# A change to a kernel

A Trainium2 kernel in raw Bass. Each change is traced through the code before it is run; then its result is given, and at the end why.

## The inputs

From the reference program:

~~~python
kernel_name = 'mk_hybrid_d1_jaxref_r8_972ff3'
~~~

The reference program's inputs, by name, type and shape:

~~~text
L0_attn_a_query: float32 [4, 512, 128]
L0_attn_a_W_qkv: float32 [384, 128]
L0_attn_a_b_qkv: float32 [384]
L0_attn_a_W_out: float32 [128, 128]
L0_attn_a_b_out: float32 [128]
L0_attn_a_weight_q: float32 [16, 3, 8]
L0_attn_a_weight_v: float32 [16, 3, 8]
L0_attn_b_Wq: float32 [128, 128]
L0_attn_b_bq: float32 [128]
L0_attn_b_Wk: float32 [128, 128]
L0_attn_b_bk: float32 [128]
L0_attn_b_Wv: float32 [128, 128]
L0_attn_b_bv: float32 [128]
L0_attn_b_Wo: float32 [128, 128]
L0_attn_b_bo: float32 [128]
L0_attn_b_Ws: float32 [16, 128]
L0_attn_b_bs: float32 [16]
L0_ffn_Wg: float32 [128, 8]
L0_ffn_W1: float32 [8, 128, 256]
L0_ffn_W2: float32 [8, 256, 128]
~~~

## The kernel

This version passes the check below. Parts that the changes do not touch are left out, as marked.

~~~python
from contextlib import ExitStack
import concourse.bass as bass
from concourse import mybir
F32 = mybir.dt.float32
F16 = mybir.dt.float16
BF16 = mybir.dt.bfloat16
ALU = mybir.AluOpType
ACT = mybir.ActivationFunctionType
AX_X = mybir.AxisListType.X
P = 128
B, L, D = 4, 512, 128
T = L // P
H, DH = 16, 8
GROUPS, HG = 4, 4
E, HID = 8, 256
HALVES = HID // P
N_GLOBAL = 64
K_TOP = L // 4
ROUNDS = K_TOP // 8
SLOT = 32
LN_EPS = 1e-5
SCALE = float(1.0 / (DH ** 0.5))
TAKEN = -3.0e38
OFF = -1.0e30
SHIFT = 24
LOCAL, GLOBAL, TOP = range(3)
BANDS = [(0, 16, 0), (16, 32, 1), (32, 64, 2), (64, 128, None)]
UNITS_Q = HG * (T + 2)
UNITS = HG * T + HG + HG // 2
ROWS = T + 2
PT_RING = 8
NG = B * GROUPS
class Steps:
    def __init__(self, eng, sem):
        self.eng, self.sem, self.n = eng, sem, 0
    def link(self, ins):
        self.n += 1
        ins.then_inc(self.sem, 1)
        self.eng.wait_ge(self.sem, self.n)
def key_range(t):
    return max(t - 1, 0), min(t + 1, T - 1) + 1
def q_units(r):
    return range(UNITS_Q * r // (T + 1), UNITS_Q * (r + 1) // (T + 1)) if r <= T else range(0)
def row_of(unit):
    g, u = divmod(unit, UNITS)
    return g * ROWS + min(u // HG, T + 1)
def shared_bank_uses():
    order = [("qk", 0), ("kv", 0), ("qk", 1), ("kv", 1), ("again", 0)]
    for g in range(NG):
        for r in range(ROWS):
            if g and r < 3:
                order.append(("norm", g - 1, r))
            order += [("tail", g // GROUPS - 1, k) for k in tail_at(g, r)]
        order += [("qk", g + 2)] * (g + 2 < NG) + [("again", g + 1)] * (g + 1 < NG) + [("kv", g + 2)] * (g + 2 < NG)
    order += [("norm", NG - 1, n) for n in range(3)] + [("tail", B - 1, k) for k in range(4)]
    uses = {}
    for u in order:
        uses[u] = len(uses)
    return uses
def tail_at(g, r):
    if g < GROUPS or r < T or g % GROUPS > 1:
        return ()
    return (2 * (g % GROUPS) + r - T,)
def build(nc, x, w_qv, w_out, haar, haar_inv, chan, rows, w_gate, w1, w2, w_qkv, w_s, w_o,
          ident, band_q, band_k, tri, iota, tie, kshift, out):
    ctx = ExitStack()
    with ctx:
        def sb(name, shape, dt=F32):
            return ctx.enter_context(nc.sbuf_tensor(name, shape, dt))
        def sem(name):
            return ctx.enter_context(nc.semaphore(name))
        WQV = sb("WQV", [P, 2 * D])
        WOUT = sb("WOUT", [P, D])
        HAAR = sb("HAAR", [P, P])
        HINV = sb("HINV", [P, P])
        CHAN = sb("CHAN", [P, 10])
        ROW = sb("ROW", [P, 5 * D])
        WG = sb("WG", [P, E])
        W1 = sb("W1", [P, E, HID])
        W2 = sb("W2", [P, E, HALVES, D])
        WQKV = sb("WQKV", [P, 3 * D])
        WS = sb("WS", [P, SLOT])
        WO = sb("WO", [P, D])
        IDENT = sb("IDENT", [P, P])
        BANDQ = sb("BANDQ", [P, 3 * P])
        BANDK = sb("BANDK", [P, 2, P], BF16)
# ... lines 87 to 89 left out
        IDB = sb("IDB", [P, P], BF16)
        IDH = sb("IDH", [P, P], F16)
        TRI = sb("TRI", [P, 2, P], BF16)
        IOTA = sb("IOTA", [P, P], BF16)
        TIE = sb("TIE", [P, E, E])
        KSH = sb("KSH", [P, 3])
        WPROD = sb("WPROD", [P, 3])
        BQV = sb("BQV", [P, 2])
        HALF = sb("HALF", [P, T])
        X = sb("X", [P, B * T, D])
        XNT_ALL = sb("XNT_ALL", [P, B * L])
        COMB = sb("COMB", [P, B * T, E])
        QKV = sb("QKV", [P, B * T, 3 * D])
        VG = sb("VG", [P, B, D])
        POS = sb("POS", [P, T, P])
        STAT = {n: sb(f"STAT_{n}", [P, T, 6]) for n in "agct"}
        MV = {n: sb(f"MV_{n}", [P, T, 2]) for n in "agct"}
        VE = {n: sb(f"VE_{n}", [P, T]) for n in "agct"}
        RSTD = {n: sb(f"RSTD_{n}", [P, T]) for n in "agct"}
        XN = {n: sb(f"XN_{n}", [P, T, D]) for n in "agct"}
        XB = [sb(f"XB{n}", [P, T, D]) for n in range(2)]
        HXT = sb("HXT", [P, L])
        QS = sb("QS", [P, L])
        VS = sb("VS", [P, L])
        PR = sb("PR", [P, L])
        CS = sb("CS", [P, L])
        GM = sb("GM", [P, T])
        GL = sb("GL", [P, T, E])
        GE = sb("GE", [P, T, E])
        GP = sb("GP", [P, T, E])
        GT = sb("GT", [P, T, E, E])
        GQ = sb("GQ", [P, T, E, E])
        GR = sb("GR", [P, T, E])
        RELU = [sb(f"RELU{n}", [P, L]) for n in range(4)]
        HID_T = [sb(f"HID{n}", [P, HALVES, L]) for n in range(2)]
        SC = sb("SC", [P, L])
        SW = sb("SW", [P, L])
        M8 = sb("M8", [P, 8])
        SEL = sb("SEL", [P, T, P], BF16)
        QST = [sb(f"QST{n}", [P, T, H, SLOT], F16) for n in range(2)]
        KST = [sb(f"KST{n}", [P, T, H, SLOT], F16) for n in range(2)]
        V32 = [sb(f"V32{n}", [P, T, H, SLOT]) for n in range(2)]
        VR = sb("VR", [P, T, H, DH])
        V3 = [sb(f"V3{n}", [P, T, H, 3, DH], BF16) for n in range(2)]
        VG2 = [sb(f"VG2{n}", [P, H // 2, SLOT]) for n in range(2)]
        OH = [sb(f"OH{n}", [P, HG, T, P], BF16) for n in range(2)]
        QT1 = [sb(f"QT1{n}", [P, L], F16) for n in range(2)]
        QT2 = sb("QT2", [P, L], F16)
        KT = [sb(f"KT{n}", [P, L], F16) for n in range(2)]
        KG = [sb(f"KG{n}", [P, N_GLOBAL], F16) for n in range(2)]
        KS = [sb(f"KS{n}", [P, K_TOP], F16) for n in range(2)]
        VSEL = [sb(f"VSEL{n}", [P, HG, SLOT]) for n in range(2)]
        MX = [sb(f"MX{n}", [P, T, HG]) for n in range(2)]
        JUNK = [sb(f"JUNK{n}", [P, 3 * P]) for n in range(2)]
        PT = [sb(f"PT{n}", [P, L]) for n in range(PT_RING)]
        OS = [sb(f"OS{n}", [P, L]) for n in range(3)]
        RD = sb("RD", [P, 3, T, HG])
        NRM = [sb(f"NRM{n}", [P, T, HG, DH]) for n in range(3)]
        AT = sb("AT", [P, T, D])
        ATT = CS
        BANK = [ctx.enter_context(nc.psum_tensor(f"BANK{n}", [P, 512], F32)) for n in range(8)]
        UP_BANK, DOWN_BANK = BANK[0:2], BANK[2:4]
        A_BANK, C_BANK = BANK[4:7], BANK[7]
        OUT_BANK = BANK[0:3]
        P2_BANK = BANK[3:5]
        P1_BANK = BANK[5:7]
        MISC = BANK[7]
        MISC16 = MISC[:, :].bitcast(F16)
        names = """first_in rest_in bias_ready consts_ready zeros_ready
            a_mv a_rstd a_xn a_haar a_haar_s a_qv a_qv_s a_prod a_coef a_coef_s a_back a_xb a_x1
            g_mv g_rstd g_xn g_t g_t_s g_logit g_sub g_exp g_comb
            c_mv c_rstd c_xn c_t c_t_s c_qkv c_stored
            sel_score sel_score_s sel_mask sel_t sel_t_s sel_pos sel_done
            stack stack_v onehot onehot_dve p1_done max_done max_all
            misc_full misc_free p2_done exp_done pv_done out_s att_done
            t_xb t_mv t_rstd t_xn t_exp t_comb stored dve_step pool_step""".split()
        S = {n: sem(n) for n in names}
        F = [{n: sem(f"ffn{f}_{n}") for n in ("up", "relu", "square", "square_act", "down", "acc")}
             for f in range(2)]
        USES = shared_bank_uses()
        def full(*use):
            return USES[use] + 1
        def free(*use):
            return USES[use]
        def seq(b):
            return slice(b * T, (b + 1) * T)
        def cols(b, t=None):
            return slice(b * L, (b + 1) * L) if t is None else slice(b * L + t * P, b * L + (t + 1) * P)
        def c_bank(c, t):
            return C_BANK if c < B - 1 else BANK[t]
        def heads(x):
            return x.rearrange("p t (h d) -> p t h d", h=H)
        block = ctx.enter_context(nc.Block())
        @block.sync
        def _(sp):
            for b in range(B):
                sp.dma_start(X[:, seq(b), :], x[:, seq(b), :]).then_inc(S["first_in"], 16)
                if b == 0:
                    for dst, src in ((HAAR[:, :], haar), (WQV[:, :], w_qv),
                                     (CHAN[:, :], chan), (ROW[:, :], rows), (WOUT[:, :], w_out),
                                     (HINV[:, :], haar_inv), (IDENT[:, :], ident), (WG[:, :], w_gate),
                                     (TIE[:, :, :], tie)):
                        sp.dma_start(dst, src).then_inc(S["first_in"], 16)
            for dst, src in ((W1[:, :, :], w1), (W2[:, :, :, :], w2), (WQKV[:, :], w_qkv),
                             (BANDK32[:, :], band_k), (TRI32[:, :], tri), (IOTA32[:, :], iota),
                             (WS[:, :], w_s), (WO[:, :], w_o), (BANDQ[:, :], band_q),
                             (KSH[:, :], kshift)):
                sp.dma_start(dst, src).then_inc(S["rest_in"], 16)
            for b in range(B):
                sp.wait_ge(F[1]["acc"], b * E + E)
                sp.dma_start(out[:, seq(b), :], X[:, seq(b), :]).then_inc(S["stored"], 16)
            sp.wait_ge(S["stored"], 16 * B)
        @block.gpsimd
        def _(pool):
            steps = Steps(pool, S["pool_step"])
            link = steps.link
            def rstd(n, b):
                pool.wait_ge(S[n + "_mv"], b + 1)
                link(nc.gpsimd.tensor_scalar(VE[n][:, :], MV[n][:, :, 1], LN_EPS, None, ALU.add))
                nc.gpsimd.tensor_tensor(RSTD[n][:, :], VE[n][:, :], HALF[:, :], ALU.pow).then_inc(S[n + "_rstd"], 1)
            def with_bias(b, row):
                bias = ROW[:, row * D:(row + 1) * D].unsqueeze(1).to_broadcast([P, T, D])
                return nc.gpsimd.tensor_tensor(XB[b % 2][:, :, :], X[:, seq(b), :], bias, ALU.add)
            def stacks(b):
                qst, kst = QST[b % 2], KST[b % 2]
                q, k = heads(QKV[:, seq(b), 0:D]), heads(QKV[:, seq(b), D:2 * D])
                nc.gpsimd.tensor_copy(qst[:, :, :, 0:DH], q)
                nc.gpsimd.tensor_copy(kst[:, :, :, 0:DH], k)
                nc.gpsimd.tensor_copy(qst[:, :, :, DH:2 * DH], q)
                link(nc.gpsimd.tensor_copy(kst[:, :, :, 2 * DH:3 * DH], k))
                nc.gpsimd.tensor_tensor(qst[:, :, :, 2 * DH:3 * DH], q, qst[:, :, :, 0:DH], ALU.subtract)
                nc.gpsimd.tensor_tensor(kst[:, :, :, DH:2 * DH], k, kst[:, :, :, 0:DH], ALU.subtract).then_inc(S["stack"], 1)
            def values(b):
                if b >= 2:
                    pool.wait_ge(S["pv_done"], (b - 1) * GROUPS * ROWS)
                with_bias(b, 4).then_inc(S["t_xb"], 1)
                v32, v3, vg2 = V32[b % 2], V3[b % 2], VG2[b % 2]
                v = heads(QKV[:, seq(b), 2 * D:3 * D])
                nc.gpsimd.tensor_copy(v32[:, :, :, 0:DH], v)
                link(nc.gpsimd.tensor_copy(v3[:, :, :, 0, :], v))
                link(nc.gpsimd.tensor_tensor(VR[:, :, :, :], v, v3[:, :, :, 0, :], ALU.subtract))
                link(nc.gpsimd.tensor_copy(v3[:, :, :, 1, :], VR[:, :, :, :]))
                nc.gpsimd.tensor_tensor(v3[:, :, :, 2, :], VR[:, :, :, :], v3[:, :, :, 1, :], ALU.subtract)
                even = QKV[0:64, b * T, 2 * D:3 * D].rearrange("p (m two d) -> p m two d", two=2, d=DH)[:, :, 0, :]
                odd = VG[64:128, b, :].rearrange("p (m two d) -> p m two d", two=2, d=DH)[:, :, 1, :]
                link(nc.gpsimd.tensor_copy(vg2[0:64, :, 0:DH], even))
                nc.gpsimd.tensor_copy(vg2[64:128, :, DH + 1:2 * DH + 1], odd).then_inc(S["stack_v"], 1)
                pool.wait_ge(S["stack_v"], b + 1)
            def onehot(g):
                if g >= 2:
                    pool.wait_ge(S["misc_full"], full("kv", g - 2))
                for i in range(HG):
                    c = g // GROUPS * SLOT + g % GROUPS * HG + i
                    for t in range(T):
                        last = nc.gpsimd.tensor_scalar(OH[g % 2][:, i, t, :], IOTA[:, :], POS[:, t, c:c + 1], None, ALU.is_equal)
                last.then_inc(S["onehot"], 1)
            def attended(g):
                pool.wait_ge(S["misc_free"], free("norm", g, 2) + 1)
                link(nc.gpsimd.tensor_tensor(NRM[0][:, :, :, :], NRM[0][:, :, :, :], NRM[1][:, :, :, :], ALU.add))
                c = g % GROUPS * HG * DH
                o = AT[:, :, c:c + HG * DH].rearrange("p t (i d) -> p t i d", i=HG)
                nc.gpsimd.tensor_tensor(o, NRM[0][:, :, :, :], NRM[2][:, :, :, :], ALU.add).then_inc(S["att_done"], 1)
            link(nc.gpsimd.memset(HALF[:, :], -0.5))
            rstd("a", 0)
            pool.wait_ge(S["first_in"], 16 * 13)
            with_bias(0, 0).then_inc(S["a_xb"], 1)
            rstd("g", 0)
# ... lines 257 to 260 left out
            for v32, vsel, vg2 in zip(V32, VSEL, VG2):
# ... lines 262 to 264 left out
                link(nc.gpsimd.memset(vg2[64:128, :, 2 * DH + 1:2 * DH + 2], 1.0))
            pool.wait_ge(S["rest_in"], 160)
            nc.gpsimd.tensor_copy(BANDK[:, :, :], BANDK32[:, :].rearrange("p (s i) -> p s i", s=2))
            nc.gpsimd.tensor_copy(TRI[:, :, :], TRI32[:, :].rearrange("p (s i) -> p s i", s=2))
            nc.gpsimd.tensor_copy(IOTA[:, :], IOTA32[:, :])
            nc.gpsimd.tensor_copy(IDB[:, :], IDENT[:, :])
            nc.gpsimd.tensor_copy(IDH[:, :], IDENT[:, :]).then_inc(S["consts_ready"], 1)
            pool.wait_ge(S["consts_ready"], 1)
            for b in range(B):
                if b + 1 < B:
                    with_bias(b + 1, 0).then_inc(S["a_xb"], 1)
                if b:
                    rstd("c", b - 1)
                if b + 1 < B:
                    rstd("g", b + 1)
                if b + 2 < B:
                    rstd("a", b + 2)
            rstd("c", B - 1)
            pool.wait_ge(S["c_stored"], B * (T + 1))
            stacks(0)
            values(0)
            pool.wait_ge(S["sel_done"], 1)
            onehot(1)
            onehot(2)
            for g in range(NG):
                b = g // GROUPS
                if g % GROUPS == 1 and b:
                    rstd("t", b - 1)
                if g + 3 < NG:
                    onehot(g + 3)
                if g:
                    attended(g - 1)
                if g % GROUPS == 1 and b + 1 < B:
                    values(b + 1)
            attended(NG - 1)
            rstd("t", B - 1)
        @block.scalar
        def _(act):
            def a_step(s, a):
                if s == 0:
                    act.wait_ge(S["a_haar"], a + 1)
                    nc.scalar.copy(HXT[:, :], A_BANK[0][:, :]).then_inc(S["a_haar_s"], 1)
                elif s == 1:
                    for n, dst in enumerate((QS, VS)):
                        act.wait_ge(S["a_qv"], 2 * a + n + 1)
                        src = A_BANK[1 + n][:, :].rearrange("p (t c) -> p t c", t=T)
                        dv = dst[:, :].rearrange("p (t c) -> p t c", t=T)
# ... lines 312 to 314 left out
                elif s == 2:
                    act.wait_ge(S["a_coef"], a + 1)
                    nc.scalar.copy(CS[:, :], A_BANK[0][:, :]).then_inc(S["a_coef_s"], 1)
                elif s == 5:
                    act.wait_ge(S["g_t"], a + 1)
                    nc.scalar.copy(XNT_ALL[:, cols(a)], A_BANK[2][:, :]).then_inc(S["g_t_s"], 1)
                elif s == 6:
                    act.wait_ge(S["g_sub"], a + 1)
                    nc.scalar.activation(GE[:, :, :], GL[:, :, :], ACT.Exp).then_inc(S["g_exp"], 1)
            def c_step(s, c):
                if s == 2:
                    act.wait_ge(S["c_t"], c + 1)
                    nc.scalar.copy(XNT_ALL[:, cols(c)], C_BANK[:, :]).then_inc(S["c_t_s"], 1)
            def tail(b, k):
                if k == 0:
                    act.wait_ge(S["misc_full"], full("tail", b, 0))
                    nc.scalar.activation(ATT[:, :], MISC[:, :], ACT.Copy, scale=1.0 / 3.0).then_inc(S["misc_free"], 1)
                elif k == 2:
                    act.wait_ge(S["misc_full"], full("tail", b, 2))
                    nc.scalar.copy(XNT_ALL[:, cols(b)], MISC[:, :]).then_inc(S["misc_free"], 1)
            def t_exp(b):
                act.wait_ge(S["misc_free"], free("tail", b, 3) + 1)
                nc.scalar.activation(GE[:, :, :], GL[:, :, :], ACT.Exp).then_inc(S["t_exp"], 1)
            def ffn(f, b, beside):
                s = F[f]
                def hidden(e):
                    for hh in range(HALVES):
                        u = (b * E + e) * HALVES + hh
                        act.wait_ge(s["up"], u + 1)
                        if e >= 2:
                            act.wait_ge(s["square_act" if hh else "square"], b * E + e - 1)
                        nc.scalar.activation(RELU[u % 4][:, :], UP_BANK[hh][:, :], ACT.Relu).then_inc(s["relu"], 1)
                    if e >= 2:
                        act.wait_ge(s["down"], b * E + e - 1)
                    act.wait_ge(s["relu"], u + 1)
                    nc.scalar.activation(HID_T[e % 2][:, 1, :], RELU[u % 4][:, :], ACT.Square).then_inc(s["square_act"], 1)
                hidden(0)
                for e in range(E):
                    if e + 1 < E:
                        hidden(e + 1)
                    beside(e)
            act.wait_ge(S["bias_ready"], 1)
            for s in range(7):
                a_step(s, 0)
            for b in range(B):
                def beside(e):
                    if b + 1 < B:
                        a_step(e, b + 1)
                    if b:
                        c_step(e, b - 1)
                ffn(0, b, beside)
            c_step(2, B - 1)
            act.wait_ge(S["sel_score"], 1)
            nc.scalar.activation(SC[:, :], BANK[5][:, :], ACT.Identity, bias=CHAN[:, 8:9]).then_inc(S["sel_score_s"], 1)
            def transposed_qk(g):
                act.wait_ge(S["misc_full"], full("qk", g))
                nc.scalar.copy(QT1[g % 2][:, :], MISC16[:, 0:L])
                nc.scalar.activation(KT[g % 2][:, :], MISC16[:, L:2 * L], ACT.Identity, bias=KSH[:, LOCAL:LOCAL + 1])
                nc.scalar.activation(KG[g % 2][:, :], MISC16[:, L:L + N_GLOBAL], ACT.Identity,
                                     bias=KSH[:, GLOBAL:GLOBAL + 1]).then_inc(S["misc_free"], 1)
            def transposed_again(g):
                act.wait_ge(S["misc_full"], full("again", g))
                nc.scalar.copy(QT2[:, :], MISC16[:, 0:L]).then_inc(S["misc_free"], 1)
            def probabilities(g, r):
                for n in range(HG // 2 if r == T + 1 else HG):
                    u = g * UNITS + r * HG + n
                    act.wait_ge(S["p2_done"], u + 1)
                    if u >= PT_RING:
                        act.wait_ge(S["pv_done"], row_of(u - PT_RING) + 1)
                    lo, hi = key_range(r) if r < T else (0, T)
                    w = (hi - lo) * P
                    nc.scalar.activation(PT[u % PT_RING][:, 0:w], P2_BANK[u % 2][:, 0:w], ACT.Exp,
                                         scale=SCALE).then_inc(S["exp_done"], 1)
            def outputs(g, n):
                act.wait_ge(S["pv_done"], g * ROWS + (T, T + 1, T + 2)[n])
                if g:
                    act.wait_ge(S["misc_full"], full("norm", g - 1, n))
                r = 64 if n == 2 else P
                nc.scalar.copy(OS[n][0:r, :], OUT_BANK[n][0:r, :]).then_inc(S["out_s"], 1)
# ... lines 394 to 413 left out
                def beside(e):
                    if b == 0 and e in (1, 4):
                        tail(B - 1, 0 if e == 1 else 2)
                    if b == 0 and e == 5:
                        t_exp(B - 1)
                ffn(1, b, beside)
        @block.vector
        def _(dve):
            steps = Steps(dve, S["dve_step"])
            link = steps.link
            def stats(n, b):
                for t in range(T):
                    last = nc.vector.bn_stats(STAT[n][:, t, :], X[:, b * T + t, :])
                link(last)
                for t in range(T):
                    last = nc.vector.bn_aggr(MV[n][:, t, :], STAT[n][:, t, :])
                last.then_inc(S[n + "_mv"], 1)
            def normalize(n, b):
                dve.wait_ge(S[n + "_rstd"], b + 1)
                for t in range(T):
                    last = nc.vector.tensor_scalar(XN[n][:, t, :], X[:, b * T + t, :], MV[n][:, t, 0:1],
                                                   RSTD[n][:, t:t + 1], ALU.subtract, ALU.mult)
                last.then_inc(S[n + "_xn"], 1)
            def gate_differences(logits, done):
                link(nc.vector.reduce_max(GM[:, :], logits, AX_X))
                nc.vector.tensor_tensor(GL[:, :, :], logits, GM[:, :].unsqueeze(2).to_broadcast([P, T, E]),
                                        ALU.subtract).then_inc(done, 1)
            def gate(n, b):
                dve.wait_ge(S[n + "_exp"], b + 1)
# ... lines 443 to 459 left out
            def a_step(s, a):
# ... lines 461 to 470 left out
                elif s == 3:
                    dve.wait_ge(S["a_back"], a + 1)
                    dve.wait_ge(S["a_xb"], a + 1)
                    nc.vector.tensor_tensor(X[:, seq(a), :], A_BANK[1][:, :].rearrange("p (t d) -> p t d", t=T),
                                            XB[a % 2][:, :, :], ALU.add).then_inc(S["a_x1"], 1)
                    dve.wait_ge(S["a_x1"], a + 1)
                    stats("g", a)
# ... lines 478 to 484 left out
            def c_step(s, c):
                if s == 0:
                    dve.wait_ge(F[0]["acc"], (c + 1) * E)
                    stats("c", c)
                elif s == 1:
                    normalize("c", c)
                elif 3 <= s < 3 + T:
                    t = s - 3
                    dve.wait_ge(S["c_qkv"], c * (T + 1) + (t + 1))
                    nc.vector.tensor_tensor(QKV[:, c * T + t, :], c_bank(c, t)[:, 0:3 * D], ROW[:, D:4 * D],
                                            ALU.add).then_inc(S["c_stored"], 1)
                elif s == 3 + T:
                    dve.wait_ge(S["c_qkv"], (c + 1) * (T + 1))
                    nc.vector.tensor_tensor(VG[64:128, c, :], c_bank(c, T)[64:128, 0:D], ROW[64:128, 3 * D:4 * D],
                                            ALU.add).then_inc(S["c_stored"], 1)
            def tail(b, k):
                if k == 1:
                    dve.wait_ge(S["misc_full"], full("tail", b, 1))
                    dve.wait_ge(S["t_xb"], b + 1)
                    nc.vector.tensor_tensor(X[:, seq(b), :], MISC[:, :].rearrange("p (t d) -> p t d", t=T), XB[b % 2][:, :, :],
                                            ALU.add).then_inc(S["misc_free"], 1)
                    dve.wait_ge(S["misc_free"], free("tail", b, 1) + 1)
                    stats("t", b)
                elif k == 2:
# ... lines 509 to 514 left out
            def ffn(f, b, beside):
                s = F[f]
                def square(e):
                    dve.wait_ge(s["relu"], (b * E + e) * HALVES + 1)
                    if e >= 2:
                        dve.wait_ge(s["down"], b * E + (e - 1))
                    r = RELU[(b * E + e) * HALVES % 4]
                    nc.vector.tensor_tensor(HID_T[e % 2][:, 0, :], r[:, :], r[:, :], ALU.mult).then_inc(s["square"], 1)
                square(0)
                for e in range(E):
                    if e + 1 < E:
                        square(e + 1)
                    dve.wait_ge(s["down"], b * E + (e + 1))
                    dve.wait_ge(s["acc"], b * E + e)
                    for t in range(T):
                        xt = X[:, b * T + t, :]
                        last = nc.vector.scalar_tensor_tensor(out=xt, in0=DOWN_BANK[e % 2][:, t * P:(t + 1) * P],
                                                              scalar=COMB[:, b * T + t, e:e + 1], in1=xt,
                                                              op0=ALU.mult, op1=ALU.add)
                    last.then_inc(s["acc"], 1)
                    beside(e)
            dve.wait_ge(S["first_in"], 16 * 13)
            stats("a", 0)
            nc.vector.tensor_tensor(WPROD[:, :], CHAN[:, 0:3], CHAN[:, 3:6], ALU.mult)
            nc.vector.tensor_scalar(BQV[:, :], CHAN[:, 6:8], float(8 ** 0.5), None, ALU.mult).then_inc(S["bias_ready"], 1)
            dve.wait_ge(S["bias_ready"], 1)
            normalize("a", 0)
# ... lines 542 to 545 left out
                def beside(e):
                    if b + 1 < B:
                        a_step(e, b + 1)
                        if e == 7:
                            dve.wait_ge(S["g_comb"], b + 2)
                    if b:
                        c_step(e, b - 1)
                    if b + 2 < B and e == 5:
                        stats("a", b + 2)
                    if b + 2 < B and e == 6:
                        normalize("a", b + 2)
# ... lines 557 to 563 left out
            for n in range(ROUNDS):
# ... lines 565 to 567 left out
                if n == 2:
                    for s in range(3, 4 + T):
                        c_step(s, B - 1)
            nc.vector.tensor_scalar(SC[:, :], SW[:, :], TAKEN, None, ALU.is_equal).then_inc(S["sel_mask"], 1)
            dve.wait_ge(S["sel_t"], 1)
            nc.vector.tensor_copy(SEL[:, :, :], BANK[1][:, :].rearrange("p (t s) -> p t s", t=T)).then_inc(S["sel_t_s"], 1)
# ... lines 574 to 577 left out
            dve.wait_ge(S["consts_ready"], 1)
            for i in range(HG):
                for t in range(T):
                    last = nc.vector.tensor_scalar(OH[0][:, i, t, :], IOTA[:, :], POS[:, t, i:i + 1], None, ALU.is_equal)
            last.then_inc(S["onehot_dve"], 1)
            def stacks(b):
                qst, kst = QST[b % 2], KST[b % 2]
                q, k = heads(QKV[:, seq(b), 0:D]), heads(QKV[:, seq(b), D:2 * D])
                if b >= 2:
                    nc.vector.memset(qst[:, :, :, SHIFT:SHIFT + 3], 0.0)
                nc.vector.tensor_copy(qst[:, :, :, 0:DH], q)
                nc.vector.tensor_copy(kst[:, :, :, 0:DH], k)
                nc.vector.tensor_copy(qst[:, :, :, DH:2 * DH], q)
                link(nc.vector.tensor_copy(kst[:, :, :, 2 * DH:3 * DH], k))
                nc.vector.tensor_tensor(qst[:, :, :, 2 * DH:3 * DH], q, qst[:, :, :, 0:DH], ALU.subtract)
                nc.vector.tensor_tensor(kst[:, :, :, DH:2 * DH], k, kst[:, :, :, 0:DH], ALU.subtract).then_inc(S["stack"], 1)
            def gathered_kv(g):
                dve.wait_ge(S["misc_full"], full("kv", g))
                nc.vector.tensor_scalar(KS[g % 2][:, :], MISC[:, 0:K_TOP], KSH[:, TOP:TOP + 1], None, ALU.add)
                nc.vector.reduce_sum(VSEL[g % 2][:, :, 0:DH],
                                     MISC[:, K_TOP:K_TOP + HG * 3 * DH].rearrange("p (i s d) -> p i d s", i=HG, s=3),
                                     AX_X).then_inc(S["misc_free"], 1)
            def maximum(g, w):
                i, t = divmod(w, T + 2)
                v = g * UNITS_Q + w
                qst, h = QST[g // GROUPS % 2], g % GROUPS * HG + i
                dve.wait_ge(S["p1_done"], v + 1)
                if t < T:
                    lo, hi = key_range(t)
                    n, off = (hi - lo) * P, (lo - t + 1) * P
                    if v >= 2:
                        dve.wait_ge(S["max_done"], v - 1)
                    nc.vector.tensor_tensor_reduce(
                        out=JUNK[v % 2][:, 0:n], in0=P1_BANK[v % 2][:, 0:n], in1=BANDQ[:, off:off + n],
                        scale=1.0, scalar=OFF, op0=ALU.add, op1=ALU.max,
                        accum_out=MX[g % 2][:, t, i:i + 1]).then_inc(S["max_done"], 1)
                elif t == T:
                    nc.vector.reduce_max(qst[:, :, h, SHIFT + TOP], P1_BANK[v % 2][:, :].rearrange("p (t s) -> p t s", t=T),
                                         AX_X).then_inc(S["max_done"], 1)
                else:
                    nc.vector.reduce_max(qst[:, :, h, SHIFT + GLOBAL],
                                         P1_BANK[v % 2][:, 0:T * N_GLOBAL].rearrange("p (t s) -> p t s", t=T),
                                         AX_X).then_inc(S["max_done"], 1)
            def maxima_in(g):
                dve.wait_ge(S["max_done"], (g + 1) * UNITS_Q)
                c = g % GROUPS * HG
                nc.vector.tensor_copy(QST[g // GROUPS % 2][:, :, c:c + HG, SHIFT + LOCAL], MX[g % 2][:, :, :]).then_inc(S["max_all"], 1)
            def divide(g, n):
                dve.wait_ge(S["misc_full"], full("norm", g, n))
# ... lines 627 to 634 left out
                else:
# ... lines 636 to 641 left out
                    for a in range(2):
                        last = nc.vector.tensor_tensor(o[:, :, :, a, :], w[:, :, :, a, 0:DH],
                                                       rd[:, :, :, a].unsqueeze(3).to_broadcast([P, T, 2, DH]), ALU.mult)
                last.then_inc(S["misc_free"], 1)
            for g in range(2):
                gathered_kv(g)
# ... lines 648 to 673 left out
                def beside(e):
                    if b == 0:
                        k = {2: 1, 3: 2, 5: 3, 6: 4}.get(e)
                        if k:
                            tail(B - 1, k)
# ... lines 679 to 684 left out
        def _(pe):
            mm = nc.tensor.matmul
            def transposes(dst, src):
                for t in range(T):
                    last = nc.tensor.transpose(dst[:, t * P:(t + 1) * P], src[:, t, :], IDENT[:, :])
                return last
            def gating(dst, b):
                for t in range(T):
                    last = mm(dst[:, t * E:(t + 1) * E], XNT_ALL[:, cols(b, t)], WG[:, :], start=True, stop=True)
                return last
            def a_step(s, a):
# ... lines 696 to 701 left out
                elif s == 1:
                    pe.wait_ge(S["a_haar_s"], a + 1)
                    for n in range(2):
                        mm(A_BANK[1 + n][:, :], WQV[:, n * D:(n + 1) * D], HXT[:, :], start=True, stop=True).then_inc(S["a_qv"], 1)
                elif s == 2:
                    pe.wait_ge(S["a_prod"], a + 1)
# ... lines 708 to 710 left out
                elif s == 3:
                    pe.wait_ge(S["a_coef_s"], a + 1)
                    mm(A_BANK[1][:, :], HINV[:, :], CS[:, :], start=True, stop=True).then_inc(S["a_back"], 1)
                elif s == 5:
                    pe.wait_ge(S["g_xn"], a + 1)
# ... lines 716 to 736 left out
            def tail(b, k):
                pe.wait_ge(S["misc_free"], free("tail", b, k))
                if k == 0:
                    pe.wait_ge(S["att_done"], (b + 1) * GROUPS)
# ... lines 741 to 750 left out
            def ffn(f, b, beside):
                s = F[f]
                def up(e):
                    for hh in range(HALVES):
                        u = (b * E + e) * HALVES + hh
                        if u >= 2:
                            pe.wait_ge(s["relu"], u - 1)
                        mm(UP_BANK[hh][:, :], W1[:, e, hh * P:(hh + 1) * P], XNT_ALL[:, cols(b)],
                           start=True, stop=True).then_inc(s["up"], 1)
                up(0)
                for e in range(E):
# ... lines 762 to 766 left out
                    if b * E + e >= 2:
                        pe.wait_ge(s["acc"], b * E + e - 1)
                    for t in range(T):
                        for hh in range(HALVES):
# ... lines 771 to 779 left out
                def beside(e):
                    if b + 1 < B:
                        a_step(e, b + 1)
                    if b:
                        c_step(e, b - 1)
# ... lines 785 to 788 left out
            last.then_inc(S["sel_score"], 1)
            pe.wait_ge(F[0]["acc"], B * E)
            for s in range(3, 4 + T):
                c_step(s, B - 1)
# ... lines 793 to 804 left out
            def transpose_stack(dst, src, g):
                c = g % GROUPS * HG
                for t in range(T):
                    last = nc.tensor.transpose(dst[:, t * P:(t + 1) * P], src[:, t, c:c + HG, :].rearrange("p h c -> p (h c)"),
                                               IDH[:, :])
                return last
            def transpose_qk(g):
                pe.wait_ge(S["stack"], g // GROUPS + 1)
                pe.wait_ge(S["misc_free"], free("qk", g))
                transpose_stack(MISC16[:, 0:L], QST[g // GROUPS % 2], g)
                transpose_stack(MISC16[:, L:2 * L], KST[g // GROUPS % 2], g).then_inc(S["misc_full"], 1)
            def transpose_again(g):
                pe.wait_ge(S["max_all"], g + 1)
                pe.wait_ge(S["misc_free"], free("again", g))
                transpose_stack(MISC16[:, 0:L], QST[g // GROUPS % 2], g).then_inc(S["misc_full"], 1)
            def gather_kv(g):
                pe.wait_ge(S["stack_v"], g // GROUPS + 1)
                if g == 0:
                    pe.wait_ge(S["onehot_dve"], 1)
                else:
                    pe.wait_ge(S["onehot"], g)
                pe.wait_ge(S["misc_free"], free("kv", g))
                par, c = g // GROUPS % 2, g % GROUPS * HG
                for t in range(T):
                    for i in range(HG):
                        mm(MISC[32 * i:32 * i + 32, 0:K_TOP], KST[par][:, t, c + i, :], OH[g % 2][:, i, t, :],
                           start=(t == 0), stop=(t == T - 1))
                for i in range(HG):
                    for t in range(T):
                        last = mm(MISC[:, K_TOP + i * 24:K_TOP + (i + 1) * 24], OH[g % 2][:, i, t, :],
                                  V3[par][:, t, c + i, :, :].rearrange("p s d -> p (s d)"), start=(t == 0), stop=(t == T - 1))
                last.then_inc(S["misc_full"], 1)
            def p1(g, w):
                i, t = divmod(w, T + 2)
                v = g * UNITS_Q + w
                r = slice(32 * i, 32 * i + 32)
                if v >= 2:
                    pe.wait_ge(S["max_done"], v - 1)
                bank = P1_BANK[v % 2]
                q = QT1[g % 2]
                if t < T:
                    lo, hi = key_range(t)
                    last = mm(bank[:, 0:(hi - lo) * P], q[r, t * P:(t + 1) * P], KT[g % 2][r, lo * P:hi * P], start=True, stop=True)
                else:
                    k, n = (KS[g % 2], K_TOP) if t == T else (KG[g % 2], N_GLOBAL)
                    for s in range(T):
                        last = mm(bank[:, s * n:(s + 1) * n], q[r, s * P:(s + 1) * P], k[r, :], start=True, stop=True)
                last.then_inc(S["p1_done"], 1)
            def p2(g, r, n):
                u = g * UNITS + r * HG + n
                bank = P2_BANK[u % 2]
                if u >= 2:
                    pe.wait_ge(S["exp_done"], u - 1)
                rows = slice(32 * n, 32 * n + 32)
                if r < T:
                    lo, hi = key_range(r)
                    first = True
                    for side, q in ((0, r - 1), (1, r + 1)):
                        if lo <= q < hi:
                            mm(bank[:, (q - lo) * P:(q - lo + 1) * P], IDB[:, :], BANDK[:, side, :],
                               start=first, stop=False, skip_group_check=True)
                            first = False
                    last = mm(bank[:, 0:(hi - lo) * P], KT[g % 2][rows, r * P:(r + 1) * P], QT2[rows, lo * P:hi * P],
                              start=False, stop=True, skip_group_check=True)
                elif r == T:
                    last = mm(bank[:, :], KS[g % 2][rows, :], QT2[rows, :], start=True, stop=True)
                else:
                    for a in range(2):
                        rows = slice(32 * (2 * n + a), 32 * (2 * n + a) + 32)
                        last = mm(bank[64 * a:64 * a + 64, :], KG[g % 2][rows, :], QT2[rows, :], start=True, stop=True)
                last.then_inc(S["p2_done"], 1)
            def pv(g, r):
                count = HG // 2 if r == T + 1 else HG
                u = g * UNITS + r * HG
                pe.wait_ge(S["exp_done"], u + count)
                if r in (0, T, T + 1) and g:
                    pe.wait_ge(S["out_s"], 3 * (g - 1) + max(r - T + 1, 0) + 1)
                par = g // GROUPS % 2
                for n in range(count):
                    pt = PT[(u + n) % PT_RING]
                    h = g % GROUPS * HG + n
                    if r < T:
                        lo, hi = key_range(r)
                        last = mm(OUT_BANK[0][32 * n:32 * n + 32, lo * P:hi * P], V32[par][:, r, h, :], pt[:, 0:(hi - lo) * P],
                                  start=(r == 0), stop=(r == T - 1), skip_group_check=True)
                    elif r == T:
                        last = mm(OUT_BANK[1][32 * n:32 * n + 32, :], VSEL[g % 2][:, n, :], pt[:, :], start=True, stop=True)
                    else:
                        last = mm(OUT_BANK[2][32 * n:32 * n + 32, :], VG2[par][:, g % GROUPS * HG // 2 + n, :], pt[:, :],
                                  start=True, stop=True)
                last.then_inc(S["pv_done"], 1)
            def norm(g, n):
                pe.wait_ge(S["out_s"], 3 * g + n + 1)
                pe.wait_ge(S["misc_free"], free("norm", g, n))
                r = 64 if n == 2 else P
                for t in range(T):
                    last = nc.tensor.transpose(MISC[:, t * r:(t + 1) * r], OS[n][0:r, t * P:(t + 1) * P], IDENT[0:r, 0:r])
                last.then_inc(S["misc_full"], 1)
            pe.wait_ge(S["sel_done"], 1)
            for g in range(2):
                transpose_qk(g)
                gather_kv(g)
            pe.wait_ge(S["misc_free"], free("qk", 1))
            for w in range(UNITS_Q):
                p1(0, w)
            transpose_again(0)
            pe.wait_ge(S["misc_free"], free("again", 0) + 1)
            for g in range(NG):
                for r in range(ROWS):
                    count = HG // 2 if r == T + 1 else HG
                    beside = q_units(r) if g + 1 < NG else ()
                    for n in range(count):
                        if r == 0 and n == 0 and g:
                            pe.wait_ge(S["misc_free"], free("again", g) + 1)
                        p2(g, r, n)
                        for w in beside[len(beside) * n // count:len(beside) * (n + 1) // count]:
# ... lines 921 to 936 left out
            for b in range(B):
                def beside(e):
                    if b == 0:
                        k = {1: 0, 2: 1, 4: 2, 5: 3}.get(e)
                        if k is not None:
                            tail(B - 1, k)
                if b == B - 1:
                    pe.wait_ge(S["misc_free"], free("tail", B - 1, 3) + 1)
                ffn(1, b, beside)
def kernel(**inputs):
# ... lines 947 to 950 left out
    A, M, W = "L0_attn_a_", "L0_attn_b_", "L0_ffn_"
    f32 = np.float32
    def per_channel(w):
        return w.transpose(0, 2, 1).reshape(D, -1)
# ... lines 955 to 968 left out
    for level, first in ((3, 0), (3, 16), (2, 32), (1, 64)):
# ... lines 970 to 996 left out
    args = {n: nc.dram_tensor(n, v.shape, mybir.dt.from_np(v.dtype), kind="ExternalInput").ap()
            for n, v in arrays.items()}
    out = nc.dram_tensor("out", (B * L, D), F32, kind="ExternalOutput").ap()
# ... lines 1000 to 1004 left out
~~~

## The check

Each version is built for the chip and then run in the instruction-level simulator with its race detector on. The run must end, and the outputs must be finite and agree with the reference within bounds. A version can fail by a data race, a semaphore race, a deadlock, NaN or inf, wrong values, a read of memory that it has not written, or a refusal by the build. The simulator fills memory that was never written with NaN and refuses most reads of bytes that still belong to an earlier tile.

## Change 1, to the kernel above

~~~diff
--- before.py
+++ after.py
@@ -20,6 +20,8 @@
 SLOT = 32
 LN_EPS = 1e-5
 SCALE = float(1.0 / (DH ** 0.5))
+KW = L + N_GLOBAL + K_TOP
+KG0, KS0 = L, L + N_GLOBAL
 TAKEN = -3.0e38
 OFF = -1.0e30
 SHIFT = 24
@@ -135,9 +137,9 @@
         OH = [sb(f"OH{n}", [P, HG, T, P], BF16) for n in range(2)]
         QT1 = [sb(f"QT1{n}", [P, L], F16) for n in range(2)]
         QT2 = sb("QT2", [P, L], F16)
-        KT = [sb(f"KT{n}", [P, L], F16) for n in range(2)]
-        KG = [sb(f"KG{n}", [P, N_GLOBAL], F16) for n in range(2)]
-        KS = [sb(f"KS{n}", [P, K_TOP], F16) for n in range(2)]
+        KALL = [sb(f"KALL{n}", [P, KW], F16) for n in range(2)]
+        KZ = [[r[:, :].bitcast(F16) for r in RELU],
+              [HID_T[i // 2][:, i % 2, :].bitcast(F16) for i in range(HG)]]
         VSEL = [sb(f"VSEL{n}", [P, HG, SLOT]) for n in range(2)]
         MX = [sb(f"MX{n}", [P, T, HG]) for n in range(2)]
         JUNK = [sb(f"JUNK{n}", [P, 3 * P]) for n in range(2)]
@@ -160,7 +162,7 @@
             g_mv g_rstd g_xn g_t g_t_s g_logit g_sub g_exp g_comb
             c_mv c_rstd c_xn c_t c_t_s c_qkv c_stored
             sel_score sel_score_s sel_mask sel_t sel_t_s sel_pos sel_done
-            stack stack_v onehot onehot_dve p1_done max_done max_all
+            heads_zero keys_in top_keys_in stack stack_v onehot onehot_dve p1_done max_done max_all
             misc_full misc_free p2_done exp_done pv_done out_s att_done
             t_xb t_mv t_rstd t_xn t_exp t_comb stored dve_step pool_step""".split()
         S = {n: sem(n) for n in names}
@@ -195,6 +197,16 @@
                              (WS[:, :], w_s), (WO[:, :], w_o), (BANDQ[:, :], band_q),
                              (KSH[:, :], kshift)):
                 sp.dma_start(dst, src).then_inc(S["rest_in"], 16)
+            sp.wait_ge(S["heads_zero"], 1)
+            def spread(g, lo, hi, done):
+                for i in range(HG):
+                    r = slice(32 * i, 32 * i + 32)
+                    sp.dma_start(KZ[g % 2][i][r, lo:hi], KALL[g % 2][r, lo:hi]).then_inc(done, 16)
+            for g in range(NG):
+                sp.wait_ge(S["misc_free"], free("qk", g) + 1)
+                spread(g, 0, KS0, S["keys_in"])
+                sp.wait_ge(S["misc_free"], free("kv", g) + 1)
+                spread(g, KS0, KW, S["top_keys_in"])
             for b in range(B):
                 sp.wait_ge(F[1]["acc"], b * E + E)
                 sp.dma_start(out[:, seq(b), :], X[:, seq(b), :]).then_inc(S["stored"], 16)
@@ -281,6 +293,11 @@
                     rstd("a", b + 2)
             rstd("c", B - 1)
             pool.wait_ge(S["c_stored"], B * (T + 1))
+            pool.wait_ge(F[0]["acc"], B * E)
+            for par in range(2):
+                for i in range(HG):
+                    last = nc.gpsimd.memset(KZ[par][i].bitcast(F32), 0.0)
+            last.then_inc(S["heads_zero"], 1)
             stacks(0)
             values(0)
             pool.wait_ge(S["sel_done"], 1)
@@ -368,9 +385,11 @@
             nc.scalar.activation(SC[:, :], BANK[5][:, :], ACT.Identity, bias=CHAN[:, 8:9]).then_inc(S["sel_score_s"], 1)
             def transposed_qk(g):
                 act.wait_ge(S["misc_full"], full("qk", g))
+                if g >= 2:
+                    act.wait_ge(S["keys_in"], 16 * HG * (g - 1))
                 nc.scalar.copy(QT1[g % 2][:, :], MISC16[:, 0:L])
-                nc.scalar.activation(KT[g % 2][:, :], MISC16[:, L:2 * L], ACT.Identity, bias=KSH[:, LOCAL:LOCAL + 1])
-                nc.scalar.activation(KG[g % 2][:, :], MISC16[:, L:L + N_GLOBAL], ACT.Identity,
+                nc.scalar.activation(KALL[g % 2][:, 0:L], MISC16[:, L:2 * L], ACT.Identity, bias=KSH[:, LOCAL:LOCAL + 1])
+                nc.scalar.activation(KALL[g % 2][:, KG0:KS0], MISC16[:, L:L + N_GLOBAL], ACT.Identity,
                                      bias=KSH[:, GLOBAL:GLOBAL + 1]).then_inc(S["misc_free"], 1)
             def transposed_again(g):
                 act.wait_ge(S["misc_full"], full("again", g))
@@ -593,7 +612,9 @@
                 nc.vector.tensor_tensor(kst[:, :, :, DH:2 * DH], k, kst[:, :, :, 0:DH], ALU.subtract).then_inc(S["stack"], 1)
             def gathered_kv(g):
                 dve.wait_ge(S["misc_full"], full("kv", g))
-                nc.vector.tensor_scalar(KS[g % 2][:, :], MISC[:, 0:K_TOP], KSH[:, TOP:TOP + 1], None, ALU.add)
+                if g >= 2:
+                    dve.wait_ge(S["top_keys_in"], 16 * HG * (g - 1))
+                nc.vector.tensor_scalar(KALL[g % 2][:, KS0:KW], MISC[:, 0:K_TOP], KSH[:, TOP:TOP + 1], None, ALU.add)
                 nc.vector.reduce_sum(VSEL[g % 2][:, :, 0:DH],
                                      MISC[:, K_TOP:K_TOP + HG * 3 * DH].rearrange("p (i s d) -> p i d s", i=HG, s=3),
                                      AX_X).then_inc(S["misc_free"], 1)
@@ -837,25 +858,27 @@
             def p1(g, w):
                 i, t = divmod(w, T + 2)
                 v = g * UNITS_Q + w
-                r = slice(32 * i, 32 * i + 32)
                 if v >= 2:
                     pe.wait_ge(S["max_done"], v - 1)
                 bank = P1_BANK[v % 2]
-                q = QT1[g % 2]
+                q, k = QT1[g % 2], KZ[g % 2][i]
                 if t < T:
+                    if w == 0:
+                        pe.wait_ge(S["keys_in"], 16 * HG * (g + 1))
                     lo, hi = key_range(t)
-                    last = mm(bank[:, 0:(hi - lo) * P], q[r, t * P:(t + 1) * P], KT[g % 2][r, lo * P:hi * P], start=True, stop=True)
+                    last = mm(bank[:, 0:(hi - lo) * P], q[:, t * P:(t + 1) * P], k[:, lo * P:hi * P], start=True, stop=True)
                 else:
-                    k, n = (KS[g % 2], K_TOP) if t == T else (KG[g % 2], N_GLOBAL)
+                    if w == T:
+                        pe.wait_ge(S["top_keys_in"], 16 * HG * (g + 1))
+                    first, n = (KS0, K_TOP) if t == T else (KG0, N_GLOBAL)
                     for s in range(T):
-                        last = mm(bank[:, s * n:(s + 1) * n], q[r, s * P:(s + 1) * P], k[r, :], start=True, stop=True)
+                        last = mm(bank[:, s * n:(s + 1) * n], q[:, s * P:(s + 1) * P], k[:, first:first + n], start=True, stop=True)
                 last.then_inc(S["p1_done"], 1)
             def p2(g, r, n):
                 u = g * UNITS + r * HG + n
                 bank = P2_BANK[u % 2]
                 if u >= 2:
                     pe.wait_ge(S["exp_done"], u - 1)
-                rows = slice(32 * n, 32 * n + 32)
                 if r < T:
                     lo, hi = key_range(r)
                     first = True
@@ -864,14 +887,14 @@
                             mm(bank[:, (q - lo) * P:(q - lo + 1) * P], IDB[:, :], BANDK[:, side, :],
                                start=first, stop=False, skip_group_check=True)
                             first = False
-                    last = mm(bank[:, 0:(hi - lo) * P], KT[g % 2][rows, r * P:(r + 1) * P], QT2[rows, lo * P:hi * P],
+                    last = mm(bank[:, 0:(hi - lo) * P], KZ[g % 2][n][:, r * P:(r + 1) * P], QT2[:, lo * P:hi * P],
                               start=False, stop=True, skip_group_check=True)
                 elif r == T:
-                    last = mm(bank[:, :], KS[g % 2][rows, :], QT2[rows, :], start=True, stop=True)
+                    last = mm(bank[:, :], KZ[g % 2][n][:, KS0:KW], QT2[:, :], start=True, stop=True)
                 else:
                     for a in range(2):
-                        rows = slice(32 * (2 * n + a), 32 * (2 * n + a) + 32)
-                        last = mm(bank[64 * a:64 * a + 64, :], KG[g % 2][rows, :], QT2[rows, :], start=True, stop=True)
+                        last = mm(bank[64 * a:64 * a + 64, :], KZ[g % 2][2 * n + a][:, KG0:KS0], QT2[:, :],
+                                  start=True, stop=True)
                 last.then_inc(S["p2_done"], 1)
             def pv(g, r):
                 count = HG // 2 if r == T + 1 else HG
~~~

### Trace

1. The diff, hunk by hunk.
- Constants: KW = 512+64+128 = 704, KG0 = 512, KS0 = 576.
- Buffers: KT, KG and KS become KALL[2], [128,704] F16. KZ[0] is four F16 views of RELU0..3; KZ[1] is four F16 views of the halves of HID0 and HID1.
- Semaphores heads_zero, keys_in and top_keys_in are new.
- SP: waits heads_zero, then per group issues 4 copies of columns 0:576 (keys_in) and 4 of 576:704 (top_keys_in).
- Pool: waits ffn0 acc, zeroes the eight KZ views, increments heads_zero.
- ACT: transposed_qk writes KALL and waits keys_in for g>=2.
- DVE: gathered_kv writes KALL[576:704] and waits top_keys_in for g>=2.
- PE: p1 and p2 contract over all 128 rows with KZ; p1 has two new waits.

2. Size and operands. KALL takes 2*704*2 = 2816 bytes per partition; the old three took 2*(1024+128+256) = 2816, so there is no growth. A RELU row is 512 F32 = 1024 F16, and 704 fit. `HID_T[i // 2][:, i % 2, :]` for i = 0..3 gives four distinct halves of 512 F32. The copies are F16 to F16 on the SP queue, so no cast. The matmul operands are F16 in SBUF with 128 partitions on both sides. p1 output is at most 512 columns. In p2 the global case has 64 stationary columns at output partition 0 or 64. All legal.

3. Does full contraction keep the values? KZ[g%2][i] has head i's 32 rows filled and the other 96 zero. The memset covers all 1024 F16 columns. spread only touches rows 32i..32i+31, so the zeros persist over all groups. Other heads' rows of QT1 and QT2 multiply zero. Those rows are transposes of QST slots that the old code already read head by head, finite there. The sum equals the old one.

4. Is the borrowed memory idle at the memset? `pool.wait_ge(F[0]["acc"], B * E)` is 32, the last accumulate of ffn0. The DVE waits `down` before each accumulate, so the last down matmuls are over. Those consume HID_T, which the squares made from RELU; the PE wait on the squares lies in left-out ffn lines, though each square also sits before the data it feeds. At the far end, ffn(1) RELU writes wait `up` >= 1, whose matmul PE issues after every p2, and matmuls complete in order. HID_T writes follow `relu`. Both ends are ordered.

5. Can spread(g) overwrite KZ while group g-2 is read? For g = 2 SP waits misc_free for ("qk",2). The use order puts ("qk",2) after all rows of group 0, so PE transposes it after p2(0,·), ACT evacuates it, and only then SP issues. The PE calls themselves are in left-out lines, but the misc_free counts demand that order. The last group, 15, follows the rows of group 13 likewise. Top keys come later still. No overlap.

6. Can KALL be overwritten while a copy reads it? transposed_qk(2) waits keys_in >= 64, and group 0 has 4*16 = 64. gathered_kv(2) waits top_keys_in >= 64. For g = 15 both ask 64*14 = 896, groups 0..13. These waits are safe if group g-1 is not partly counted. By then PE has executed p1(g-1), which waited 64*g, so the count is settled.

7. Do the SP waits on misc_free have a single meaning? Uses are qk0=0, kv0=1, qk1=2, kv1=3, again0=4. SP waits 1, 2, 3, 4 for the first two groups. PE does not refill MISC before the previous use is freed, so ACT and DVE increments are serial. This question closes.

8. Is there a cycle? SP needs heads_zero, which Pool gives after ffn0 alone. p1(0,0) needs spread(0), which needs qk0 evacuated; `p1(0, T)` needs top keys from kv0. ACT and DVE supply both without p1. The output stores come after spread(15), before which nothing needs them. No hang appears.

9. What does keys_in >= 64 mean at p1(0,0)? The prologue on PE is `for g in range(2): transpose_qk(g); gather_kv(g)`, then `wait misc_free, free("qk", 1)`, then p1. ACT's transposed_qk(1) has no keys_in wait, since that begins at g = 2. SP, after issuing the four group 0 key copies, waits misc_free >= 2, issues the four top copies, waits misc_free >= 3, and issues the four group 1 key copies on the same keys_in. Nothing in that chain waits for a group 0 copy to land. Up to eight copies worth 128 increments may be outstanding when PE waits for 64.

10. Can the group 1 increments fill that wait? The Trainium skill's DMA page says completion is not FIFO per issuing engine, and that two DMAs in flight on one semaphore let the wait for the first pass on increments of the second. For example, 60 from group 0 and 4 from group 1 give 64 while a head's rows are not all landed. `top_keys_in` has the same form: spread(1) top copies follow at misc_free >= 4, with p1(0,T) waiting 64. So both waits can be met by different increments, and the PE read of KZ[0] would then be unordered with the copy.

11. Does it recur later? spread(2) comes after transpose_qk(2), which follows p1(1,·) in group 0's loop, and p1(1,0) waited 128. From group 2 on, earlier copies have landed before new ones start. The hole is only between groups 0 and 1. By contrast, the older DMA waits take full totals: first_in 16*13 for 13 copies, rest_in 160 for 10, stored 16*4. None of those is an intermediate count with later copies outstanding.

12. Weighing. Values, space, aliasing and buffer reuse all close. The one open place is the intermediate wait on keys_in (and top_keys_in) in the prologue, where group 1's copies are not ordered after the wait for group 0. A detector that follows increments should report it at the wait, before any wrong read. The remaining doubt is whether it treats copies of one queue as completing in order. The forecast is a semaphore race on keys_in.

Verdict before the run: it fails with a semaphore race (chance of passing: 30 in 100).

### Result

The version failed with a semaphore race.

~~~text
SemaphoreRace: PE (I-6035) waits for semaphore $142 keys_in >= 64, which can be met by SP (I-77) (incremented it to 16), SP (I-78) (incremented it to 32), SP (I-79) (incremented it to 48), SP (I-80) (incremented it to 64) and also by SP (I-87) (incremented it to 80), SP (I-88) (incremented it to 96), SP (I-89) (incremented it to 112), SP (I-90) (incremented it to 128): on hardware the wait may pass after either.
~~~

## Trying a fix

Steps 9 and 10 found it: PE's keys_in >= 64 is met by I-77 to I-80 of group 0 or by group 1's I-87 to I-90. SP must see the earlier group's full count before reusing either semaphore; top_keys_in needs the same.

~~~diff
--- before.py
+++ after.py
@@ -205,6 +205,10 @@
             for g in range(NG):
                 sp.wait_ge(S["misc_free"], free("qk", g) + 1)
+                if g:
+                    sp.wait_ge(S["keys_in"], 16 * HG * g)
                 spread(g, 0, KS0, S["keys_in"])
                 sp.wait_ge(S["misc_free"], free("kv", g) + 1)
+                if g:
+                    sp.wait_ge(S["top_keys_in"], 16 * HG * g)
                 spread(g, KS0, KW, S["top_keys_in"])
             for b in range(B):
~~~

Before group g's copies, SP waits for 64*g, the exact total of groups 0 to g-1. Every later increment therefore follows those that a PE, ACT or DVE wait counts. The new waits need only copies that SP has already issued, so they add no cycle, semaphore or buffer. The remaining risk is a second fault hidden by this early stop, such as an overlap on the borrowed RELU and HID_T memory in left-out lines. A pass is likely. Chance of passing: 87 in 100.

The patched version passed the check.

With both waits the check reports no race; the version was not run on a chip. It cures the fault. "SP must see" is too strong: `transposed_qk` and `gathered_kv` could wait for the earlier group from g = 1 instead. Group 1's copies no longer overlap group 0's on the same semaphore. The message named only `keys_in`, and no run tested the `top_keys_in` wait alone. For g >= 2 the waits are likely redundant, but that rests on PE's order in left-out lines.

## Why change 1 failed

The deciding rule is in the Trainium skill's DMA page: a DMA's engines finish independently, so a later DMA's increments can fill an earlier count. Later increments are harmless when ordered after the wait, or after the increments that it counted. Before the change no DMA stood here: ACT and DVE wrote `KT`, `KG` and `KS`, and `misc_free` rose one bank use at a time. A chip would be harmed: PE could read `KZ[0]` while some of its rows still hold the memset's zeros. That harm is not run.

The trace in hindsight. The forecast was right. Steps 9 and 10 decided it, with the right pair of groups.
Step 5 is false in "the misc_free counts demand that order": group 0's rows add no shared-bank use, since again0 is use 4 and ("qk", 2) is use 5. Only PE's program order in left-out lines can put that transpose after p2(0,·).
Steps 6, 8 and 11 lean on the same unseen lines, and step 4 on left-out ffn lines.
Step 8 is also false in "after ffn0 alone": Pool first waits `c_stored` >= `B * (T + 1)`, whose last increments DVE gives inside the selection rounds. The printed waits on that path do not depend on the key copies, so this adds no cycle.
The result settles the doubt of step 12: copies of one SP queue are not taken as completing in order.

To carry over. When a change adds DMA copies that count on one semaphore across loop trips, check at each wait for an intermediate total whether a later trip's copies can be issued before that wait has passed and before the copies that it counts have landed. Look first at a prologue that runs two trips ahead.
